# A change to a kernel

A Trainium2 kernel in raw Bass. Each change is traced through the code before it is run; then its result is given, and at the end why.

## The inputs

From the reference program:

~~~python
kernel_name = 'mk_xattn_ffn_d2_seqx_r8_659a2a'
~~~

The reference program's inputs, by name, type and shape:

~~~text
x: float32 [16, 56, 256]
ctx_2048: float32 [16, 1500, 256]
L0_xattn_Wq: float32 [256, 256]
L0_xattn_bq: float32 [256]
L0_xattn_Wkv: float32 [256, 512]
L0_xattn_bkv: float32 [512]
L0_xattn_Wp: float32 [256, 256]
L0_xattn_bp: float32 [256]
L0_ffn_gate_w: float32 [256, 32]
L0_ffn_wg: float32 [32, 256, 96]
L0_ffn_wu: float32 [32, 256, 96]
L0_ffn_wd: float32 [32, 96, 256]
L0_ffn_sg: float32 [256, 192]
L0_ffn_su: float32 [256, 192]
L0_ffn_sd: float32 [192, 256]
L1_xattn_decay: float32 []
L1_xattn_W_in: float32 [256, 256]
L1_xattn_b_in: float32 [256]
L1_xattn_W_out: float32 [256, 256]
L1_xattn_b_out: float32 [256]
L1_xattn_gamma: float32 [256]
L1_xattn_beta: float32 [256]
L1_ffn_router_w: float32 [8, 256]
L1_ffn_w1: float32 [8, 352, 256]
L1_ffn_w2: float32 [8, 256, 176]
~~~

## The kernel

This version passes the check below. Parts that the changes do not touch are left out, as marked.

~~~python
import math
from contextlib import ExitStack
import concourse.bass as bass
from concourse import mybir
BATCH, SEQ, DIM = 16, 56, 256
TOK = BATCH * SEQ
LCTX = 1500
NKEY = BATCH * LCTX
HEADS, HDIM = 16, 16
P = 128
NC = DIM // P
TT = 2 * SEQ
NTT = TOK // TT
HALF = TOK // 2
TPH = HALF // TT
KT = 125
# ... lines 17 to 19 left out
VGEN = 2 * GEN
CT = 24
CK = CT * KT
NCH = NKEY // CK
QB = P
NQB = TOK // QB
SB = 500
NPIECE = CK // SB
# ... lines 28 to 33 stand in the diff
HROWS = PARTS * HDIM
QROWS = HDIM + HROWS
SROWS = 6
MROWS = SROWS + HROWS
ROWS1 = 64
QUAD = 32
# ... lines 40 to 47 left out
BANK = 512
ROUND = 12582912.0
HALFWORD = 8388608.0 + 25600.0
OFFSET = 1024.0
QMAX = 127.0
EPS = 1e-5
LOG255 = math.log(255.0)
TINY = 1e-8
def build(nc, t):
    f32, bf16, f16 = mybir.dt.float32, mybir.dt.bfloat16, mybir.dt.float16
    ALU, ACT, AX = mybir.AluOpType, mybir.ActivationFunctionType, mybir.AxisListType
    pe, act, dve, pool, sp = nc.tensor, nc.scalar, nc.vector, nc.gpsimd, nc.sync
    ctx = ExitStack()
    stages = [ctx]
    def semaphore(name):
        return stages[-1].enter_context(nc.semaphore(name))
    def stage(program):
        with ExitStack() as own:
            stages.append(own)
            program()
            nc.all_engine_barrier()
            stages.pop()
    def two(name):
        return [semaphore(f"{name}{u}") for u in range(2)]
    def sbuf(st, name, shape, dt=f32):
        return st.enter_context(nc.sbuf_tensor(name, shape, dt))
    def psum(st, name, shape, dt=f32):
        return st.enter_context(nc.psum_tensor(name, shape, dt))
# ... lines 76 to 78 left out
    def dve_done(ins):
        ins.then_inc(dve_wrote, 1)
        dve.wait_ge(dve_wrote, 1).then_inc(dve_wrote, -1)
    def pool_done(ins):
        ins.then_inc(pool_wrote, 1)
        pool.wait_ge(pool_wrote, 1).then_inc(pool_wrote, -1)
# ... lines 85 to 87 left out
    NROWS = HEADS * QROWS
    k_rows = scratch("k_rows", (NROWS, NKEY), bf16)
    t_rows = scratch("t_rows", (SROWS, NBATCH, HEADS * TBATCH, KT), bf16)
    q_rows = scratch("q_rows", (NROWS, TOK), bf16)
    q_scale = scratch("q_scale", (TOK, HEADS), f32)
# ... lines 93 to 95 left out
    def token_tiles(x):
        return x.rearrange("(t p) d -> p t d", p=TT)
    def bcast(vec, n):
        return vec.rearrange("(a n) -> a n", a=1).to_broadcast([n, vec.shape[0]])
    def halves_of(w):
        return w.rearrange("(c p) n -> p c n", p=P)
    ident = sbuf(ctx, "ident", [P, P])
    ident_b = sbuf(ctx, "ident_b", [P, P], bf16)
    resid = sbuf(ctx, "resid", [TT, NTT, DIM])
# ... lines 105 to 108 left out
    av = sbuf(ctx, "av", [P, HALF])
    hT = sbuf(ctx, "hT", [P, NC, TOK])
    wp = sbuf(ctx, "wp", [P, NC, DIM])
    unit_max = sbuf(ctx, "unit_max", [QB, NQB, NCH * NPIECE])
# ... lines 113 to 120 stand in the diff
    vr = sbuf(key_st, "vr", [KT, CT, HDIM])
    vt0 = sbuf(key_st, "vt0", [KT, CT, HDIM], f16)
    e_home = sbuf(key_st, "e_home", [P, SLOTS, 2, HALF])
    less = sbuf(key_st, "less", [KT, QUAD], f16)
    sq = sbuf(key_st, "sq", [QB, NQB, HEADS])
    run_max = sbuf(key_st, "run_max", [QB, NQB])
    shift = sbuf(key_st, "shift", [QB, NQB])
    shift_parts = sbuf(key_st, "shift_parts", [QB, NQB, SROWS], bf16)
    decay = sbuf(key_st, "decay", [P, 1])
    vr_ld, vr_free, vt_ready = semaphore("vr_ld"), semaphore("vr_free"), semaphore("vt_ready")
# ... lines 131 to 138 stand in the diff
                               pattern=[[-1, P]], channel_multiplier=1).then_inc(ident_ready, 1)
# ... lines 140 to 146 stand in the diff
            sp.dma_start(resid[:, :, :], token_tiles(t["x"])).then_inc(x_landed, 16)
        pool_program()
        dve_program()
        pe_program()
        sp_program()
    constants()
    class LayerNorm:
# ... lines 154 to 159 left out
        def on_dve(self):
            for i in range(NTT):
                last = dve.bn_stats(self.stats[:, i, :], self.x[:, i, :])
            dve_done(last)
            for i in range(NTT):
                last = dve.bn_aggr(self.mv[:, i, :], self.stats[:, i, :])
            dve_done(last)
            dve.tensor_scalar(self.std[:, :], self.mv[:, :, 1], EPS, None, ALU.add).then_inc(self.var_ready, 1)
            dve.wait_ge(self.std_ready, 1).then_inc(self.std_ready, -1)
            dve_done(dve.reciprocal(self.std[:, :], self.std[:, :]))
            for i in range(NTT):
                last = dve.tensor_scalar(self.h[:, i, :], self.x[:, i, :], self.mv[:, i, 0:1], self.std[:, i:i + 1],
                                         ALU.subtract, ALU.mult)
            return last
        def on_act(self):
            act.wait_ge(self.var_ready, 1).then_inc(self.var_ready, -1)
            act.activation(self.std[:, :], self.std[:, :], ACT.Sqrt).then_inc(self.std_ready, 1)
    def transpose_tokens(h, ps):
        for c in range(NC):
            for i in range(NTT):
# ... lines 180 to 188 stand in the diff
            for c in range(NC):
# ... lines 190 to 295 stand in the diff
    VCOLS = CT * HDIM // 2
    def load_queries(h, y):
        sp.wait_ge(q1_free[y], 1).then_inc(q1_free[y], -1)
        for i in range(PARTS):
            lo = ROWS1 + i * HDIM
            sp.dma_start(q1[y][lo:lo + HDIM, :], q_rows[bass.ds(h * QROWS, HDIM), :]).then_inc(q1_ld[y], 16)
# ... lines 302 to 305 left out
    def load_first(h, j, u):
        sp.wait_ge(k1_free[u], 1).then_inc(k1_free[u], -1)
        sp.dma_start(k1[u][ROWS1:ROWS1 + HROWS, 0:CK],
                     k_rows[bass.ds(h * HROWS + DIM, HROWS), bass.ds(j * CK, CK)]).then_inc(k1_ld[u], 16)
# ... lines 310 to 320 left out
    def load_values(h, j):
        groups = CT // VGEN
# ... lines 323 to 346 left out
    def scaled_values(h, half):
        if half == 0:
            pool.wait_ge(vr_ld, 16).then_inc(vr_ld, -16)
        part = vr[:, half * VTILES:(half + 1) * VTILES, :]
# ... lines 351 to 359 left out
    def keys_and_values():
        st = ExitStack()
        home = e_home[:, :, :, :].rearrange("p s g n -> p (s g n)")
        cx = [home[:, u * NC * GK:(u + 1) * NC * GK].rearrange("p (c n) -> p c n", c=NC) for u in range(3)]
        lo = 3 * NC * GK
        wkv = home[:, lo:lo + NC * 2 * DIM].rearrange("p (c n) -> p c n", c=NC)
        lo += NC * 2 * DIM
        vb = [home[0:KT, lo:lo + VGEN * DIM].rearrange("p (h t d) -> p h t d", h=HEADS, d=HDIM),
# ... lines 368 to 400 stand in the diff
                                   "scales_ready", "home_free"))
        s_full, s_free, t_copied, t_out = (semaphore(n) for n in ("s_full", "s_free", "t_copied", "t_out"))
        wkv_landed, bk_landed, bv_landed, bias_ready = (
            semaphore(n) for n in ("wkv_landed", "bk_landed", "bv_landed", "k_bias_ready"))
        cx_ld, cx_free = ([semaphore(f"{n}{u}") for u in range(3)] for n in ("cx_ld", "cx_free"))
        k_full, k_free, v_full, v_free = (semaphore(n) for n in ("k_full", "k_free", "v_full", "v_free"))
        v_ready, v_kept, v_out, v_seen = semaphore("v_ready"), semaphore("v_kept"), two("v_out"), semaphore("v_seen")
# ... lines 408 to 411 left out
        mid_ready, low_ready = semaphore("mid_ready"), semaphore("low_ready")
# ... lines 413 to 418 stand in the diff
            return parts[n % 4][:, :, 0:DIM].rearrange("p t (h d) -> p t h d", d=HDIM)
        def part(i, n):
            return parts[n % 4][:, :, DIM:].rearrange("p t (h r) -> p t h r", r=HROWS)[:, :, :, i * HDIM:(i + 1) * HDIM]
# ... lines 422 to 433 left out
        class Count:
            def __init__(self):
                self.used = 0
            def next(self):
                self.used += 1
                return self.used % 2
# ... lines 440 to 455 stand in the diff
                    load_ctx(n + 3)
                if n % 2 == 1:
# ... lines 458 to 460 left out
                                 vb[g % 2][:, :, :, :].rearrange("p h t d -> p h (t d)")).then_inc(v_out[g % 2], 16)
# ... lines 462 to 467 stand in the diff
            sp.wait_ge(v_out[1], 16).then_inc(v_out[1], -16)
        def pe_program():
            def project(n, p, piece):
# ... lines 471 to 476 left out
                halves = ((psk[m % 2], 0), (psv[m % 2], DIM))
# ... lines 478 to 484 stand in the diff
                        if i == 1:
# ... lines 486 to 488 left out
            turned = Count()
            def turn(n, lo, piece):
                if in_stage(n) and lo == 0:
                    pe.wait_ge(low_ready, 1).then_inc(low_ready, -1)
                for i in range(lo, lo + 2):
                    if in_stage(n):
                        ps = pst[turned.next()]
                        pe.wait_ge(turn_free, 1).then_inc(turn_free, -1)
# ... lines 497 to 499 left out
                        last.then_inc(rows_full, 1)
                    if i < GEN - 1:
                        piece(2 * lo + 2 + i - lo)
            def turn_scales(batch, piece=None):
                for r in range(PARTS):
# ... lines 505 to 508 left out
                    pe.wait_ge(turn_free, 1).then_inc(turn_free, -1)
                    flat = t_parts[batch % 2][:, r, :, :].rearrange("p h t -> p (h t)")
                    for b in range(TB):
                        last = pe.transpose(ps[:, b, 0:KT], flat[:, b::TB], ident_b[0:KT, 0:KT])
                    last.then_inc(rows_full, 1)
            def pieces(n):
                def piece(b):
                    if not in_stage(n) or b >= NQB:
                        return
                    if b == 0:
                        pe.wait_ge(rows_kept, 1).then_inc(rows_kept, -1)
                    pe.wait_ge(s_free, 1).then_inc(s_free, -1)
                    pe.matmul(first_bank(n, b)[:, 0:GK], q0[:, b * QB:(b + 1) * QB],
# ... lines 522 to 528 stand in the diff
                pe.wait_ge(shift_ready, 1).then_inc(shift_ready, -1)
                for i, lo in enumerate((0, 4)):
                    pe.wait_ge(s_free, 1).then_inc(s_free, -1)
                    for b in range(lo, min(lo + 4, NQB)):
                        last = pe.matmul(ps1[i][0:SROWS, (b - lo) * QB:(b - lo + 1) * QB], shift_parts[:, b, :],
# ... lines 534 to 541 left out
            def spread_tops():
                pe.wait_ge(v_most_ready, 1).then_inc(v_most_ready, -1)
                for c in range(NC):
                    last = pe.matmul(turned_tops[:, c * P:(c + 1) * P], v_wide[:, c, :], ident[:, :], start=True, stop=True)
                last.then_inc(v_all_ready, 1)
# ... lines 547 to 555 stand in the diff
                piece = pieces(n - 1)
# ... lines 557 to 571 left out
            pe.wait_ge(s_free, 4).then_inc(s_free, -4)
            pe.wait_ge(k_free, 2).then_inc(k_free, -2)
            pe.wait_ge(turn_free, 2).then_inc(turn_free, -2)
        def dve_program():
# ... lines 576 to 590 left out
            def maximum(n, b):
# ... lines 592 to 597 left out
                else:
                    dve_done(top)
                    dve.sem_inc(s_free, 1)
                    dve.sem_inc(rows_used, 1)
            def value_top(n, half):
# ... lines 603 to 607 left out
                dve.tensor_reduce(top, vg, axis=AX.X, op=ALU.max, apply_absolute_value=True).then_inc(top_done, 1)
            def value_seen(n, half):
                dve.wait_ge(top_done, 1).then_inc(top_done, -1)
                if n % TOPS == TOPS - 1:
                    cols = slice(half * P, (half + 1) * P)
                    lo, to = ((0, TOPS + 1), (1, 0))[n // TOPS % 2]
                    most = v_amax[:, cols] if n == NGEN - 1 else v_tops[:, to, cols]
                    tops = v_tops[:, lo:lo + TOPS + 1, cols]
                    dve_done(dve.tensor_reduce(most, tops.rearrange("p s c -> p c s"), axis=AX.X, op=ALU.max))
                if half == 1 and n % 2 == 1:
                    dve.sem_inc(v_seen, 1)
# ... lines 619 to 633 stand in the diff
            dve_done(dve.scalar_tensor_tensor(bias[:, :], bias_part[1], ident[0:PARTS, 1:2], bias[:, :],
                                              ALU.mult, ALU.add))
            dve_done(dve.memset(ones[:, :], 1.0))
            dve.scalar_tensor_tensor(bias[:, :], bias_part[2], ident[0:PARTS, 2:3], bias[:, :],
# ... lines 638 to 644 stand in the diff
                dve.sem_inc(q1_free[u], 1)
                dve.sem_inc(q2_free[u], 1)
# ... lines 647 to 652 stand in the diff
                maximum(n - 4, 4 * p + 1)
                dve.wait_ge(k_full, 1).then_inc(k_full, -1)
                dve.tensor_reduce(amax[m % 2][:, :, :], keys_of(m), axis=AX.X, op=ALU.max, apply_absolute_value=True)\
# ... lines 656 to 658 left out
                scale = tiles_of(k_scale, n, 2 * p, 2)
                scale_wait()
                dve.tensor_scalar(scale, amax[m % 2][:, :, :], 1.0 / QMAX, TINY, ALU.mult, ALU.max).then_inc(scale_step, 1)
# ... lines 662 to 666 left out
                dve.reciprocal(inv, scale).then_inc(scale_step, 1)
# ... lines 668 to 698 left out
        def pool_program():
# ... lines 700 to 721 left out
            def low_part(n):
                pool.wait_ge(mid_ready, 1).then_inc(mid_ready, -1)
                pool.tensor_tensor(part(2, n), by_head(rest[n % 2]), part(1, n), ALU.subtract).then_inc(low_ready, 1)
# ... lines 725 to 736 stand in the diff
                    .then_inc(kq_ready, 1)
# ... lines 738 to 757 left out
        def act_program():
# ... lines 759 to 773 left out
            def copy_rows(n, i):
# ... lines 775 to 779 left out
                copied = act.activation(rows[u][:, :, i * KT:(i + 1) * KT], pst[copied_turns.next()][:, :, 0:KT], ACT.Copy)
# ... lines 781 to 788 left out
            def copy_scales(batch):
                if batch > 0:
                    act.wait_ge(t_out, 16 * SROWS).then_inc(t_out, -16 * SROWS)
                for r in range(PARTS):
                    act.wait_ge(rows_full, 1).then_inc(rows_full, -1)
# ... lines 794 to 796 left out
                    act.sem_inc(turn_free, 1)
# ... lines 798 to 801 left out
            def high_part(n):
                act.wait_ge(kq_ready, 1).then_inc(kq_ready, -1)
                act.activation(part(0, n), by_head(kq[n % 2]), ACT.Copy).then_inc(high_ready, 1)
            def mid_part(n):
                act.wait_ge(rest_ready, 1).then_inc(rest_ready, -1)
# ... lines 807 to 816 stand in the diff
                    if batch_of(n - 4) is None:
# ... lines 818 to 826 left out
                if in_stage(n - 1):
# ... lines 828 to 833 stand in the diff
                    copy_rows(n - 3, i)
# ... lines 835 to 840 stand in the diff
                    act.sem_inc(chunk_stored, 1)
# ... lines 842 to 845 left out
            act.wait_ge(rows_used, 2).then_inc(rows_used, -2)
# ... lines 847 to 857 left out
    LAST = (HEADS - 1) % (P // HDIM) * HDIM
    SPREAD = {(NCH - 2, 4): (0, 0), (NCH - 2, 12): (0, 1), (NCH - 1, 4): (1, 0), (NCH - 1, 12): (1, 1)}
    LAG = 5
    QUART = HALF // 2
# ... lines 862 to 869 left out
    def attention():
        st = ExitStack()
# ... lines 872 to 898 left out
        ps1 = [psA[:, i, :] for i in range(4)]
        psp = psA[0:TT, :, :].rearrange("p b (i n) -> p (b i) n", n=DIM)
# ... lines 901 to 905 left out
        e_wrote = semaphore("e_wrote")
        s2_ready, s1_ready, s1_free = (semaphore(n) for n in ("s2_ready", "s1_ready", "s1_free"))
        pair_ready = semaphore("pair_ready")
        z_landed, raw_landed, raw_free, wp_landed, wp_last_landed, bp_landed = (
            semaphore(n) for n in ("z_landed", "raw_landed", "raw_free", "wp_landed", "wp_last_landed", "bp_landed"))
        z_ready, z_spread, scales_turned, wp_ready, wp_scaled, heads_ready = (
            semaphore(n) for n in ("z_ready", "z_spread", "scales_turned", "wp_ready", "wp_scaled", "heads_ready"))
        fold_ready, z_folded, av_folded, last_ready = (
            semaphore(n) for n in ("fold_ready", "z_folded", "av_folded", "last_ready"))
# ... lines 915 to 922 left out
        class Turn:
            def __init__(self):
                self.used, self.banks = 0, 4
            def next(self):
                self.used += 1
                return ps1[self.used % self.banks]
# ... lines 929 to 949 left out
        def sp_program():
# ... lines 951 to 972 left out
            def load_sums_half(c):
                rows = P if c == 0 else LAST
# ... lines 975 to 1029 left out
        def pe_program():
# ... lines 1031 to 1049 left out
            def score_pair(i, u, y):
                rows = slice(ROWS1, ROWS1 + MROWS)
# ... lines 1052 to 1055 left out
            def piece(n, y):
# ... lines 1057 to 1059 left out
                rows = slice(ROWS1, ROWS1 + HROWS)
# ... lines 1061 to 1112 left out
            def sum_values(u, half):
                pe.wait_ge(vt_ready, 1).then_inc(vt_ready, -1)
                flat = vt[u][:, :, :].rearrange("p t d -> p (t d)")
# ... lines 1116 to 1125 left out
            def spread_z(c, g):
                rows = P if c == 0 else LAST
# ... lines 1128 to 1133 left out
            def project(tiles):
                for i in tiles:
# ... lines 1136 to 1138 left out
                    for c in range(NC):
                        rows = P if c == 0 else LAST
                        pe.matmul(psp[:, i, :], hT[0:rows, c, i * TT:(i + 1) * TT], wp[0:rows, c, :],
                                  start=False, stop=False, skip_group_check=True)
            def project_last():
# ... lines 1144 to 1154 left out
                for i in range(NTT):
                    rows = slice(i // TPH * QUAD, i // TPH * QUAD + HDIM)
# ... lines 1157 to 1537 left out
        def on_pe(self, hT, used=None):
# ... lines 1539 to 1592 left out
        def on_act(self):
            ffn = self.ffn
            for h, x, n, g in self.halves():
                act.wait_ge(self.gate_full, 1).then_inc(self.gate_full, -1)
                act.activation(ffn.gate[0:n, :], ffn.ps_gate[0:n, 0:HALF], ACT.Silu).then_inc(self.gate_ready, 1)
                if h == 0:
                    act.wait_ge(self.comb_turned, 1).then_inc(self.comb_turned, -1)
                    act.activation(self.combT[:, :], ffn.ps_turn[0:self.rows, 0:TOK], ACT.Copy)\
                       .then_inc(self.comb_ready, 1)
        def on_dve(self):
            ffn = self.ffn
            for h, x, n, g in self.halves():
                dve.wait_ge(self.gate_ready, 1).then_inc(self.gate_ready, -1)
                dve.wait_ge(self.w_full, 1).then_inc(self.w_full, -1)
                dve_done(dve.tensor_tensor(ffn.weighted[h % 2][0:n, :], ffn.ps_w[0:n, 0:HALF], ffn.gate[0:n, :], ALU.mult))
                dve.sem_inc(self.w_read, 1)
                if h >= 2:
                    dve.wait_ge(self.dn_done, 1).then_inc(self.dn_done, -1)
                dve.wait_ge(self.up_full, 1).then_inc(self.up_full, -1)
                dve.tensor_tensor(ffn.hid[h % 2][0:n, :], ffn.ps_up[0:n, 0:HALF], ffn.weighted[h % 2][0:n, :], ALU.mult)\
                   .then_inc(self.hid_ready, 1)
            dve.wait_ge(self.dn_done, 2).then_inc(self.dn_done, -2)
            dve_done(dve.tensor_tensor(resid[:, :, :], resid[:, :, :], ffn.ps_down, ALU.add))
# ... lines 1616 to 1629 left out
        def on_dve(vals, mask):
            for i in range(NTT):
                last = dve.max(top[:, i, :], vals[:, i, :])
            dve_done(last)
            for i in range(NTT):
                last = dve.match_replace(out=marked[:, i, :], in_to_replace=top[:, i, :], in_values=vals[:, i, :],
                                         imm_value=-3.0e38)
            dve_done(last)
            dve_done(dve.tensor_tensor(mask[:, :, :], marked[:, :, pad:], vals[:, :, pad:], ALU.not_equal))
# ... lines 1639 to 1650 left out
        psp = psb[0:TT, :, :].rearrange("p b (i n) -> p (b i) n", n=DIM)
        psr = psb[0:TT, 3, :].rearrange("p (i n) -> p i n", n=BANK // NTT)
        norm = LayerNorm(st, resid, h, "0")
        top, choose = top_mask(st, "0", N_EXP0, PAD0)
        gw_landed = semaphore("gw_landed")
        h_ready, h_turned, hT_ready, gated = (semaphore(n) for n in ("h0_ready", "h0_turned", "hT0_ready", "gated0"))
        pad_ready, score_ready = semaphore("pad_ready"), semaphore("score_ready")
        def sp_program():
            sp.dma_start(gw[:, :, :], halves_of(t["L0_ffn_gate_w"])).then_inc(gw_landed, 16)
            experts.on_sp(t["gu0"], t["dn0"])
        def pool_program():
            experts.on_pool()
        def pe_program():
            pe.wait_ge(h_ready, 1).then_inc(h_ready, -1)
            transpose_tokens(h, ps).then_inc(h_turned, 1)
            pe.wait_ge(gw_landed, 16).then_inc(gw_landed, -16)
            pe.wait_ge(hT_ready, 1).then_inc(hT_ready, -1)
            project_tokens(hT, gw, psr, N_EXP0).then_inc(gated, 1)
            experts.on_pe(hT, used)
        def act_program():
            norm.on_act()
            act.wait_ge(pad_ready, 1).then_inc(pad_ready, -1)
            act.wait_ge(gated, 1).then_inc(gated, -1)
            act.activation(score[:, :, PAD0:], psr[:, :, 0:N_EXP0], ACT.Sigmoid).then_inc(score_ready, 1)
            experts.on_act()
# ... lines 1676 to 1706 left out
        psp = psb[0:TT, :, :].rearrange("p b (i n) -> p (b i) n", n=DIM)
        psr = psb[0:TT, 3, :].rearrange("p (i n) -> p i n", n=BANK // NTT)
# ... lines 1709 to 1713 left out
        h_ready, h_turned, hT_ready, routed = (semaphore(n) for n in ("h1_ready", "h1_turned", "hT1_ready", "routed"))
        diff_ready, exp_ready = semaphore("diff_ready"), semaphore("exp_ready")
        def sp_program():
            sp.dma_start(rw[:, :, :], halves_of(t["router_wT"])).then_inc(rw_landed, 16)
            sp.dma_start(gamma[:, :], bcast(t["L1_xattn_gamma"], TT)).then_inc(gb_landed, 16)
            sp.dma_start(beta[:, :], bcast(t["L1_xattn_beta"], TT)).then_inc(gb_landed, 16)
            experts.on_sp(t["gu1"], t["dn1"], used)
# ... lines 1721 to 1727 left out
        def pe_program():
            pe.wait_ge(sel_ready, 1).then_inc(sel_ready, -1)
            for i in range(NTT):
                last = pe.matmul(psp[:, i, :], sel[:, i * TT:(i + 1) * TT], summary[:, :], start=True, stop=True)
            last.then_inc(summed, 1)
            pe.wait_ge(h_ready, 1).then_inc(h_ready, -1)
            transpose_tokens(h, ps).then_inc(h_turned, 1)
            pe.wait_ge(rw_landed, 16).then_inc(rw_landed, -16)
            pe.wait_ge(hT_ready, 1).then_inc(hT_ready, -1)
            project_tokens(hT, rw, psr, N_EXP1).then_inc(routed, 1)
            experts.on_pe(hT)
        def act_program():
            norm_z.on_act()
            norm_y.on_act()
            norm_1.on_act()
            act.wait_ge(diff_ready, 1).then_inc(diff_ready, -1)
            act.activation(diff[:, :, :], diff[:, :, :], ACT.Exp).then_inc(exp_ready, 1)
            experts.on_act()
# ... lines 1746 to 1777 left out
        st = ExitStack()
        h = sbuf(st, "h0", [TT, NTT, DIM])
        ps, psb = psum(st, "ps_a", [P, 4, BANK]), psA
# ... lines 1781 to 1783 left out
        first, second = Experts(st, "0", N_ALL0, F0, ffn), Experts(st, "1", N_EXP1, F1, ffn)
# ... lines 1785 to 1832 left out
~~~

## The check

Each version is built for the chip and then run in the instruction-level simulator with its race detector on. The run must end, and the outputs must be finite and agree with the reference within bounds. A version can fail by a data race, a semaphore race, a deadlock, NaN or inf, wrong values, a read of memory that it has not written, or a refusal by the build. The simulator fills memory that was never written with NaN and refuses most reads of bytes that still belong to an earlier tile.

## Change 1, to the kernel above

~~~diff
--- before.py
+++ after.py
@@ -28,6 +28,7 @@
 SLOTS = 8
 TBATCH = 48
 STORED = 30
+QTURNS = (8, 9, 10, 12)
 TOPS = 4
 NBATCH = NKEY // (KT * TBATCH)
 PARTS = 3
@@ -113,8 +114,10 @@
     key_st = ExitStack()
     k_scale = sbuf(key_st, "k_scale", [KT, HEADS, NKEY // KT])
     k_inv = sbuf(key_st, "k_inv", [KT, NKEY // KT, HEADS])
-    k1 = [sbuf(key_st, f"k1_{u}", [ROWS1 + MROWS, CK + P - KT], bf16) for u in range(2)]
-    k2 = [sbuf(key_st, f"k2_{u}", [MROWS, CK + P - KT], bf16) for u in range(2)]
+    KHOME = 3008
+    k_home = sbuf(key_st, "k_home", [P, 4 * KHOME], bf16)
+    k1 = [k_home[0:ROWS1 + MROWS, u * KHOME:u * KHOME + CK + P - KT] for u in range(2)]
+    k2 = [k_home[0:MROWS, (2 + u) * KHOME:(2 + u) * KHOME + CK + P - KT] for u in range(2)]
     q1 = [sbuf(key_st, f"q1_{u}", [ROWS1 + MROWS, TOK], bf16) for u in range(2)]
     q2 = [sbuf(key_st, f"q2_{u}", [MROWS, TOK], bf16) for u in range(2)]
     sk = [sbuf(key_st, f"sk{u}", [KT, CT]) for u in range(2)]
@@ -131,8 +134,9 @@
     k1_ld, k1_free, k2_ld, k2_free, sk_ld, q1_ld, q1_free, q2_ld, q2_free = (
         two(n) for n in ("k1_ld", "k1_free", "k2_ld", "k2_free", "sk_ld", "q1_ld", "q1_free", "q2_ld", "q2_free"))
     shift_ready, shift_turned, q2_ready = (semaphore(n) for n in ("shift_ready", "shift_turned", "q2_ready"))
+    x_landed = semaphore("x_landed")
     def constants():
-        ident_ready, ident_b_ready, x_landed = semaphore("ident_ready"), semaphore("ident_b_ready"), semaphore("x_landed")
+        ident_ready, ident_b_ready = semaphore("ident_ready"), semaphore("ident_b_ready")
         def pool_program():
             pool_done(pool.memset(ident[:, :], 0.0))
             pool.affine_select(out=ident[:, :], in_=ident[:, :], compare_op=ALU.not_equal, fill=1.0, base=0,
@@ -140,7 +144,6 @@
         def dve_program():
             dve.wait_ge(ident_ready, 1).then_inc(ident_ready, -1)
             dve.tensor_copy(ident_b[:, :], ident[:, :]).then_inc(ident_b_ready, 1)
-            dve.wait_ge(x_landed, 16).then_inc(x_landed, -16)
         def pe_program():
             pe.wait_ge(ident_b_ready, 1).then_inc(ident_b_ready, -1)
         def sp_program():
@@ -180,9 +183,10 @@
                 last = pe.transpose(ps[:, 2 * c + i // TPH, (i % TPH) * TT:(i % TPH + 1) * TT],
                                     h[:, i, c * P:(c + 1) * P], ident[0:TT, 0:TT])
         return last
-    def copy_transposed(hT, ps):
+    def copy_transposed(hT, ps, on_act=False):
         for c in range(NC):
-            last = dve.tensor_copy(hT[:, c, :].rearrange("p (b n) -> p b n", b=2), ps[:, 2 * c:2 * c + 2, 0:HALF])
+            to, what = hT[:, c, :].rearrange("p (b n) -> p b n", b=2), ps[:, 2 * c:2 * c + 2, 0:HALF]
+            last = act.activation(to, what, ACT.Copy) if on_act else dve.tensor_copy(to, what)
         return last
     def project_tokens(hT, w, ps, width=DIM):
         for i in range(NTT):
@@ -190,106 +194,6 @@
                 last = pe.matmul(ps[:, i, 0:width], hT[:, c, i * TT:(i + 1) * TT], w[:, c, 0:width],
                                  start=(c == 0), stop=(c == NC - 1))
         return last
-    def queries():
-        st = ExitStack()
-        h = sbuf(st, "h", [TT, NTT, DIM])
-        wq = sbuf(st, "wq", [P, NC, DIM])
-        bq = sbuf(st, "bq", [TT, DIM])
-        q = sbuf(st, "q", [TT, NTT, DIM])
-        rest = sbuf(st, "q_rest", [TT, NTT, DIM])
-        amax = sbuf(st, "q_amax", [TT, NTT * HEADS])
-        scale = sbuf(st, "q_scale_sb", [TT, NTT * HEADS])
-        parts = sbuf(st, "q_parts", [TT, NTT, HEADS, QROWS], bf16)
-        rows = sbuf(st, "q_rows_sb", [P, NROWS // P, TOK], bf16)
-        ps = psum(st, "ps_q", [P, 4, BANK])
-        psp = ps[0:TT, :, :].rearrange("p b (i n) -> p (b i) n", n=DIM)
-        psr = [psum(st, f"ps_qrows{i}", [P, 2 * BANK], bf16) for i in range(4)]
-        wq_landed, bq_landed, q_stored = semaphore("wq_landed"), semaphore("bq_landed"), semaphore("q_stored")
-        h_ready, h_turned, hT_ready, q_ready = (
-            semaphore(n) for n in ("hq_ready", "hq_turned", "hTq_ready", "q_ready"))
-        parts_ready, pair_turned, pair_copied = (semaphore(n) for n in ("q_parts_ready", "q_turned", "q_copied"))
-        rows_ready, scale_ready = semaphore("q_rows_ready"), semaphore("q_scale_ready")
-        norm = LayerNorm(st, resid, h, "q")
-        NPAIR = NROWS // P
-        def sp_program():
-            sp.dma_start(wq[:, :, :], halves_of(t["L0_xattn_Wq"])).then_inc(wq_landed, 16)
-            sp.dma_start(bq[:, :], bcast(t["L0_xattn_bq"], TT)).then_inc(bq_landed, 16)
-            sp.wait_ge(scale_ready, 1).then_inc(scale_ready, -1)
-            sp.dma_start(token_tiles(q_scale), scale[:, :].rearrange("p (t h) -> p t h", h=HEADS))\
-              .then_inc(q_stored, 16)
-            sp.wait_ge(rows_ready, 1).then_inc(rows_ready, -1)
-            sp.dma_start(q_rows.rearrange("(b r) n -> r b n", r=P), rows[:, :, :]).then_inc(q_stored, 16)
-            sp.wait_ge(q_stored, 32).then_inc(q_stored, -32)
-        def act_program():
-            norm.on_act()
-        def pe_program():
-            pe.wait_ge(h_ready, 1).then_inc(h_ready, -1)
-            transpose_tokens(h, ps).then_inc(h_turned, 1)
-            pe.wait_ge(wq_landed, 16).then_inc(wq_landed, -16)
-            pe.wait_ge(hT_ready, 1).then_inc(hT_ready, -1)
-            project_tokens(hT, wq, psp).then_inc(q_ready, 1)
-            pe.wait_ge(parts_ready, 1).then_inc(parts_ready, -1)
-            flat = parts[:, :, :, :].rearrange("p t h r -> p t (h r)")
-            for b in range(NPAIR):
-                if b >= 4:
-                    pe.wait_ge(pair_copied, 1).then_inc(pair_copied, -1)
-                for i in range(NTT):
-                    last = pe.transpose(psr[b % 4][:, i * TT:(i + 1) * TT], flat[:, i, b * P:(b + 1) * P],
-                                        ident_b[0:TT, 0:TT])
-                last.then_inc(pair_turned, 1)
-            pe.wait_ge(pair_copied, 3).then_inc(pair_copied, -3)
-        def dve_program():
-            norm.on_dve().then_inc(h_ready, 1)
-            dve.wait_ge(h_turned, 1).then_inc(h_turned, -1)
-            copy_transposed(hT, ps).then_inc(hT_ready, 1)
-            dve.wait_ge(bq_landed, 16).then_inc(bq_landed, -16)
-            dve.wait_ge(q_ready, 1).then_inc(q_ready, -1)
-            dve_done(dve.tensor_tensor(q[:, :, :], psp, bq[:, :].rearrange("p (o n) -> p o n", o=1)
-                                       .to_broadcast([TT, NTT, DIM]), ALU.add))
-            flat = q[:, :, :].rearrange("p t n -> p (t n)")
-            groups = NTT * HEADS
-            xg = flat.rearrange("p (g d) -> p g d", d=HDIM)
-            def per_group(x):
-                return x[:, :].rearrange("p (g o) -> p g o", o=1).to_broadcast([TT, groups, HDIM])
-            dve_done(dve.tensor_scalar(flat, flat, 1.0 / math.sqrt(HDIM), None, ALU.mult))
-            dve_done(dve.tensor_reduce(amax[:, :], xg, axis=AX.X, op=ALU.max, apply_absolute_value=True))
-            dve_done(dve.tensor_scalar(scale[:, :], amax[:, :], 1.0 / QMAX, TINY, ALU.mult, ALU.max))
-            dve.sem_inc(scale_ready, 1)
-            dve_done(dve.reciprocal(amax[:, :], scale[:, :]))
-            dve_done(dve.tensor_tensor(xg, xg, per_group(amax), ALU.mult))
-            dve_done(dve.tensor_scalar(flat, flat, ROUND, ROUND, ALU.add, ALU.subtract))
-            qh = q[:, :, :].rearrange("p t (h d) -> p t h d", d=HDIM)
-            rh = rest[:, :, :].rearrange("p t (h d) -> p t h d", d=HDIM)
-            def part(i):
-                return parts[:, :, :, i * HDIM:(i + 1) * HDIM]
-            for i in range(NTT):
-                last = dve.tensor_copy(part(0)[:, i], qh[:, i])
-            dve_done(last)
-            dve_done(dve.tensor_tensor(xg, xg, per_group(scale), ALU.mult))
-            for i in range(NTT):
-                last = dve.tensor_copy(part(1)[:, i], qh[:, i])
-            dve_done(last)
-            for i in range(NTT):
-                last = dve.tensor_tensor(rh[:, i], qh[:, i], part(1)[:, i], ALU.subtract)
-            dve_done(last)
-            for i in range(NTT):
-                last = dve.tensor_copy(part(2)[:, i], rh[:, i])
-            dve_done(last)
-            for i in range(NTT):
-                last = dve.tensor_tensor(part(3)[:, i], rh[:, i], part(2)[:, i], ALU.subtract)
-            last.then_inc(parts_ready, 1)
-            for b in range(NPAIR):
-                dve.wait_ge(pair_turned, 1).then_inc(pair_turned, -1)
-                copied = dve.tensor_copy(rows[:, b, :], psr[b % 4][:, 0:TOK])
-                if b < NPAIR - 1:
-                    copied.then_inc(pair_copied, 1)
-            copied.then_inc(rows_ready, 1)
-        sp_program()
-        act_program()
-        pe_program()
-        dve_program()
-        st.close()
-    stage(queries)
     ctxT = t["ctxT"].rearrange("(c p) n -> p c n", p=P)
     NBLK = NROWS // P
     VTILES = CT // 2
@@ -368,33 +272,59 @@
               sbuf(st, "vb1", [KT, HEADS, VGEN, HDIM])]
         lo += VGEN * DIM
         kq = [home[0:KT, lo:lo + GEN * DIM].rearrange("p (t d) -> p t d", d=DIM), sbuf(st, "kq1", [KT, GEN, DIM])]
-        bk = sbuf(st, "bk", [PARTS, DIM])
         bv = sbuf(st, "bv", [KT, DIM])
-        bias = sbuf(st, "k_bias", [PARTS, DIM], bf16)
+        bk = kq[1][0:PARTS, 0:2, :].rearrange("p t n -> p (t n)")
+        bias = sbuf(st, "k_bias", [PARTS, 2 * DIM], bf16)
         ones = sbuf(st, "k_ones", [PARTS, KT], bf16)
         rest = [sbuf(st, f"krest{u}", [KT, GEN, DIM]) for u in range(2)]
         scaled = [sbuf(st, f"k_scaled{u}", [KT, 2, DIM]) for u in range(2)]
         amax = [sbuf(st, f"k_amax{u}", [KT, 2, HEADS]) for u in range(2)]
         parts = [sbuf(st, f"kparts{u}", [KT, GEN, NROWS], bf16) for u in range(4)]
-        bias_rest = rest[0][0:PARTS, 0, :]
-        bias_part = [parts[0][0:PARTS, i, 0:DIM] for i in range(PARTS)]
+        bias_rest = rest[0][0:PARTS, 0:2, :].rearrange("p t n -> p (t n)")
+        bias_part = [parts[0][0:PARTS, i, 0:2 * DIM] for i in range(PARTS)]
         rows = [sbuf(st, f"krows{u}", [P, NBLK, GK], bf16) for u in range(2)]
         warm = sbuf(st, "warm", [1, 1])
         v_tops = sbuf(st, "v_tops", [KT, TOPS + 2, DIM])
         q0 = sbuf(st, "q0", [HROWS, TOK], bf16)
-        t_parts = [sbuf(st, f"t_parts{u}", [KT, PARTS, HEADS, TBATCH], bf16) for u in range(2)]
+        TB = HEADS * TBATCH // P
+        PT = PARTS * HEADS * TBATCH
+        t_home = sbuf(st, "t_home", [P, PT + PARTS * TB * KT], bf16)
+        t_parts = [x.rearrange("p (r h t) -> p r h t", r=PARTS, h=HEADS) for x in (
+            sbuf(st, "t_parts0", [KT, PT], bf16)[:, :], t_home[0:KT, 0:PT])]
+        t_rows_sb = t_home[:, PT:].rearrange("p (r b k) -> p r b k", r=PARTS, k=KT)
         t_rest = sbuf(st, "t_rest", [KT, GEN, HEADS])
-        TB = HEADS * TBATCH // P
-        t_rows_sb = sbuf(st, "t_rows_sb", [P, PARTS, TB, KT], bf16)
+        GROUPS = NTT * HEADS
+        q = t_home[0:TT, 0:2 * NTT * DIM].bitcast(f32)
+        h = q.rearrange("p (t n) -> p t n", n=DIM)
+        kh = k_home
+        q_parts = kh[0:TT, 0:NTT * NROWS]
+        lo = NTT * NROWS
+        q_rows_sb = [kh[:, lo + u * TOK:lo + (u + 1) * TOK] for u in range(2)]
+        lo += 2 * TOK
+        wq = kh[:, lo:lo + 2 * NC * DIM].bitcast(f32).rearrange("p (c n) -> p c n", c=NC)
+        lo += 2 * NC * DIM
+        q_amax, q_sc = (kh[0:TT, lo + i * 2 * GROUPS:lo + (i + 1) * 2 * GROUPS].bitcast(f32) for i in range(2))
+        q0_in = sbuf(st, "q0_in", [TT, NTT, PARTS, HDIM], bf16)
+        norm = LayerNorm(st, resid, h, "q")
         ps_k = [psum(st, f"ps_k{i}", [P, BANK]) for i in range(2)]
         ps_v = [psum(st, f"ps_v{i}", [P, BANK]) for i in range(2)]
         psk, psv = ([x[0:KT, :].rearrange("p (t n) -> p t n", n=DIM) for x in banks] for banks in (ps_k, ps_v))
         tops_turned, turned_tops = ps_v[0][:, 0:NC * KT].rearrange("p (c k) -> p c k", k=KT), ps_v[1][0:KT, 0:DIM]
         v_most = sbuf(st, "v_most", [P, NC])
-        v_wide = sbuf(st, "v_wide", [P, NC, KT])
-        pst = [psum(st, f"ps_krows{i}", [P, NBLK, P], bf16) for i in range(2)]
-        ps1 = [psum(st, f"ps_first{i}", [QB, BANK]) for i in range(2)]
-        q0_landed, rows_kept, rows_used = (semaphore(n) for n in ("q0_landed", "rows_kept", "rows_used"))
+        v_wide = hT[:, :, 0:KT]
+        ps_q = psum(st, "ps_q", [P, 4, BANK])
+        pst = [ps_q[:, i, :].bitcast(bf16).rearrange("p (b k) -> p b k", k=P) for i in range(2)]
+        ps1 = [ps_q[:, 2 + i, :] for i in range(2)]
+        q0_turned = ps1[0].bitcast(bf16)[0:HROWS, 0:TOK]
+        psp = ps_q[0:TT, :, :].rearrange("p b (i n) -> p (b i) n", n=DIM)
+        wq_landed, h_ready, h_turned, hT_ready, q_ready, q_kept, q_stored, sc_ready, sc_stored = (
+            semaphore(n) for n in ("wq_landed", "hq_ready", "hq_turned", "hTq_ready", "q_ready", "q_kept", "q_stored",
+                                   "q_sc_ready", "q_sc_stored"))
+        ints_ready, qv_ready, qh_ready, qr_ready, qm_ready, ql_ready, q0_ready, q0_in_ready, q0_made = (
+            semaphore(n) for n in ("q_ints_ready", "q_values_ready", "q_high_ready", "q_rest_ready", "q_mid_ready",
+                                   "q_low_ready", "q0_ready", "q0_in_ready", "q0_made"))
+        q_copied = semaphore("q_copied")
+        rows_kept, rows_used = semaphore("rows_kept"), semaphore("rows_used")
         chunk_stored, sq_landed, decay_landed = (semaphore(n) for n in ("chunk_stored", "sq_landed", "decay_landed"))
         v_amax_ready, v_turned, v_most_ready, v_all_ready, v_inv_ready, scales_ready, home_free = (
             semaphore(n) for n in ("v_amax_ready", "v_turned", "v_most_ready", "v_all_ready", "v_inv_ready",
@@ -413,6 +343,12 @@
         parts_free, rows_full, turn_free, rows_copied = (
             semaphore(n) for n in ("parts_free", "rows_full", "turn_free", "rows_copied"))
         rows_out = two("rows_out")
+        def q_part(i):
+            return q_parts.rearrange("p (g r) -> p g r", r=QROWS)[:, :, i * HDIM:(i + 1) * HDIM]
+        def q_groups():
+            return q.rearrange("p (g d) -> p g d", d=HDIM)
+        def per_group(x):
+            return x.rearrange("p (g o) -> p g o", o=1).to_broadcast([TT, GROUPS, HDIM])
         def by_head(x):
             return x[:, :, :].rearrange("p t (h d) -> p t h d", d=HDIM)
         def ints(n):
@@ -440,16 +376,15 @@
         def sp_program():
             def load_ctx(n):
                 sp.dma_start(cx[n % 3][:, :, :], ctxT[:, :, n * GK:(n + 1) * GK]).then_inc(cx_ld[n % 3], 16)
+            sp.dma_start(bk[:, 0:DIM], bcast(t["L0_xattn_bkv"][0:DIM], PARTS)).then_inc(bk_landed, 16)
+            sp.dma_start(bk[:, DIM:], bcast(t["L0_xattn_bq"], PARTS)).then_inc(bk_landed, 16)
             sp.dma_start(wkv[:, :, :], halves_of(t["L0_xattn_Wkv"])).then_inc(wkv_landed, 16)
             load_ctx(0)
-            sp.dma_start(bk[:, :], bcast(t["L0_xattn_bkv"][0:DIM], PARTS)).then_inc(bk_landed, 16)
+            sp.dma_start(wq, halves_of(t["L0_xattn_Wq"])).then_inc(wq_landed, 16)
             sp.dma_start(bv[:, :], bcast(t["L0_xattn_bkv"][DIM:2 * DIM], KT)).then_inc(bv_landed, 16)
             load_ctx(1)
             load_ctx(2)
-            for i in range(PARTS):
-                sp.dma_start(q0[i * HDIM:(i + 1) * HDIM, :], q_rows[0:HDIM, :]).then_inc(q0_landed, 16)
             sp.dma_start(decay[:, :], bcast(t["L1_xattn_decay"], P)).then_inc(decay_landed, 16)
-            sp.dma_start(sq[:, :, :], q_scale.rearrange("(b p) h -> p b h", p=QB)).then_inc(sq_landed, 16)
             for n in range(NGEN):
                 sp.wait_ge(cx_free[n % 3], 1).then_inc(cx_free[n % 3], -1)
                 if n + 3 < NGEN:
@@ -462,6 +397,12 @@
                     if g == NGEN // 2 - 1:
                         sp.wait_ge(v_out[1 - g % 2], 16).then_inc(v_out[1 - g % 2], -16)
                         sp.sem_inc(home_free, 1)
+                if n == 5:
+                    sp.wait_ge(sc_ready, 1).then_inc(sc_ready, -1)
+                    sp.dma_start(token_tiles(q_scale), q_sc.rearrange("p (t h) -> p t h", h=HEADS)).then_inc(sc_stored, 16)
+                if n == 8:
+                    sp.wait_ge(sc_stored, 16).then_inc(sc_stored, -16)
+                    sp.dma_start(sq[:, :, :], q_scale.rearrange("(b p) h -> p b h", p=QB)).then_inc(sq_landed, 16)
                 if n == STORED + 1:
                     sp.wait_ge(chunk_stored, 1).then_inc(chunk_stored, -1)
                     load_first_chunk()
@@ -478,7 +419,7 @@
                 for i in range(2):
                     if in_stage(n):
                         tile = slice((2 * p + i) * KT, (2 * p + i + 1) * KT)
-                        pe.matmul(psk[m % 2][:, i, :], ones[:, :], bias[:, :], start=True, stop=False)
+                        pe.matmul(psk[m % 2][:, i, :], ones[:, :], bias[:, 0:DIM], start=True, stop=False)
                         for c in range(NC):
                             last = [pe.matmul(ps[:, i, :], cx[u][:, c, tile], wkv[:, c, lo:lo + DIM],
                                               start=(c == 0 and lo > 0), stop=(c == NC - 1)) for ps, lo in halves]
@@ -522,7 +463,31 @@
                               rows[n % 2][0:HROWS, DIM // P, :], start=True, stop=True, tile_position=(0, 0))\
                       .then_inc(s_full, 1)
                 return piece
-            pe.wait_ge(q0_landed, 48).then_inc(q0_landed, -48)
+            def project_queries():
+                pe.wait_ge(wq_landed, 16).then_inc(wq_landed, -16)
+                pe.wait_ge(hT_ready, 1).then_inc(hT_ready, -1)
+                for i in range(NTT):
+                    pe.matmul(psp[:, i, :], ones[:, 0:TT], bias[:, DIM:], start=True, stop=False)
+                    for c in range(NC):
+                        last = pe.matmul(psp[:, i, :], hT[:, c, i * TT:(i + 1) * TT], wq[:, c, :], start=False,
+                                         stop=(c == NC - 1))
+                last.then_inc(q_ready, 1)
+            def turn_first_queries():
+                pe.wait_ge(s_free, 1).then_inc(s_free, -1)
+                pe.wait_ge(q0_in_ready, 1).then_inc(q0_in_ready, -1)
+                for i in range(NTT):
+                    last = pe.transpose(q0_turned[:, i * TT:(i + 1) * TT],
+                                        q0_in[:, i, :, :].rearrange("p r d -> p (r d)"), ident_b[0:TT, 0:TT])
+                last.then_inc(q0_made, 1)
+            def turn_queries(b):
+                if b == 0:
+                    pe.wait_ge(ql_ready, 1).then_inc(ql_ready, -1)
+                ps = pst[turned.next()].rearrange("p b k -> p (b k)")
+                pe.wait_ge(turn_free, 1).then_inc(turn_free, -1)
+                for i in range(NTT):
+                    last = pe.transpose(ps[:, i * TT:(i + 1) * TT], q_parts[:, i * NROWS + b * P:i * NROWS + (b + 1) * P],
+                                        ident_b[0:TT, 0:TT])
+                last.then_inc(rows_full, 1)
             pe.wait_ge(bias_ready, 1).then_inc(bias_ready, -1)
             pe.wait_ge(wkv_landed, 16).then_inc(wkv_landed, -16)
             def shift_rows():
@@ -547,9 +512,21 @@
             no_piece = pieces(-1)
             for n in range(NGEN):
                 piece = pieces(n - 4)
+                if n == 4:
+                    pe.wait_ge(q0_ready, 1).then_inc(q0_ready, -1)
                 for p in range(2):
                     project(n, p, piece)
                     turn(n - 3, 2 * p, piece)
+                    if (n, p) == (0, 1):
+                        pe.wait_ge(h_ready, 1).then_inc(h_ready, -1)
+                        transpose_tokens(h, ps_q).then_inc(h_turned, 1)
+                    if (n, p) == (1, 0):
+                        project_queries()
+                    if (n, p) == (3, 0):
+                        turn_first_queries()
+                if n in QTURNS:
+                    for b in range(2):
+                        turn_queries(QTURNS.index(n) * 2 + b)
                 if in_stage(n - 3) and batch_of(n - 3) is not None:
                     turn_scales(batch_of(n - 3))
             for n in range(NGEN - 3, NGEN):
@@ -619,15 +596,29 @@
             def largest_values():
                 dve.wait_ge(v_turned, 1).then_inc(v_turned, -1)
                 dve_done(dve.tensor_reduce(v_most[:, :], tops_turned, axis=AX.X, op=ALU.max))
-                dve.tensor_copy(v_wide[:, :, :], v_most[:, :].rearrange("p (c o) -> p c o", o=1).to_broadcast([P, NC, KT]))\
+                dve.tensor_copy(v_wide, v_most[:, :].rearrange("p (c o) -> p c o", o=1).to_broadcast([P, NC, KT]))\
                    .then_inc(v_most_ready, 1)
             def value_scales():
                 dve.wait_ge(v_all_ready, 1).then_inc(v_all_ready, -1)
                 dve_done(dve.tensor_scalar(v_scale[:, :], turned_tops, 1.0 / QMAX, TINY, ALU.mult, ALU.max))
                 dve.reciprocal(v_inv[:, :], v_scale[:, :]).then_inc(v_inv_ready, 1)
-            dve.wait_ge(bk_landed, 16).then_inc(bk_landed, -16)
-            dve_done(dve.tensor_copy(bias_part[0], bk[:, :]))
-            dve_done(dve.tensor_tensor(bias_rest, bk[:, :], bias_part[0], ALU.subtract))
+            def query_scales():
+                dve.wait_ge(q_kept, 1).then_inc(q_kept, -1)
+                dve.sem_inc(s_free, 2)
+                dve_done(dve.tensor_reduce(q_amax, q_groups(), axis=AX.X, op=ALU.max, apply_absolute_value=True))
+                dve_done(dve.tensor_scalar(q_sc, q_amax, 1.0 / QMAX, TINY, ALU.mult, ALU.max))
+                dve.sem_inc(sc_ready, 1)
+                dve_done(dve.reciprocal(q_amax, q_sc))
+            def query_ints():
+                dve_done(dve.tensor_tensor(q_groups(), q_groups(), per_group(q_amax), ALU.mult))
+                dve_done(dve.tensor_scalar(q_part(0), q_groups(), ROUND, ROUND, ALU.add, ALU.subtract))
+                dve.sem_inc(ints_ready, 1)
+                first = q_parts.rearrange("p (t x) -> p t x", t=NTT)[:, :, 0:HDIM]
+                dve.tensor_copy(q0_in[:, :, :, :], first.rearrange("p t (o d) -> p t o d", o=1)
+                                .to_broadcast([TT, NTT, PARTS, HDIM])).then_inc(q0_in_ready, 1)
+            dve.wait_ge(bk_landed, 32).then_inc(bk_landed, -32)
+            dve_done(dve.tensor_copy(bias_part[0], bk))
+            dve_done(dve.tensor_tensor(bias_rest, bk, bias_part[0], ALU.subtract))
             dve_done(dve.tensor_copy(bias_part[1], bias_rest))
             dve_done(dve.tensor_tensor(bias_part[2], bias_rest, bias_part[1], ALU.subtract))
             dve_done(dve.tensor_scalar(bias[:, :], bias_part[0], ident[0:PARTS, 0:1], None, ALU.mult))
@@ -638,7 +629,8 @@
                                      ALU.mult, ALU.add).then_inc(bias_ready, 1)
             dve_done(dve.memset(v_tops[:, 0, :], 0.0))
             dve.sem_inc(k_free, 2)
-            dve.sem_inc(s_free, 2)
+            dve.wait_ge(x_landed, 16).then_inc(x_landed, -16)
+            norm.on_dve().then_inc(h_ready, 1)
             for u in range(2):
                 dve.sem_inc(k1_free[u], 1)
                 dve.sem_inc(k2_free[u], 1)
@@ -647,6 +639,15 @@
             dve.sem_inc(vr_free, 1)
             for m in range(2 * NGEN):
                 n, p = divmod(m, 2)
+                if m == 4:
+                    query_scales()
+                if m == 5:
+                    query_ints()
+                if m == 7:
+                    dve.wait_ge(q0_made, 1).then_inc(q0_made, -1)
+                    dve_done(dve.tensor_copy(q0[:, :], q0_turned))
+                    dve.sem_inc(s_free, 1)
+                    dve.sem_inc(q0_ready, 1)
                 maximum(n - 4, 4 * p)
                 if m > 0:
                     scaled_keys(m - 1)
@@ -725,12 +726,22 @@
             pool.memset(less[:, 0:QUAD - 3], 0.0)
             pool.memset(less[:, QUAD - 2:], 0.0)
             pool.memset(less[:, QUAD - 3:QUAD - 2], -1.0)
-            for u in range(2):
-                pool_done(pool.memset(k2[u][:, CK:], 0.0))
-                pool_done(pool.memset(k1[u][ROWS1:, CK:], 0.0))
             pool.wait_ge(bv_landed, 16).then_inc(bv_landed, -16)
             for n in range(NGEN):
                 q4, r4 = by_head(kq[n % 2]), by_head(rest[n % 2])
+                if n == 2:
+                    pool.wait_ge(ints_ready, 1).then_inc(ints_ready, -1)
+                    pool.tensor_tensor(q_groups(), q_part(0), per_group(q_sc), ALU.mult).then_inc(qv_ready, 1)
+                if n == 4:
+                    pool.wait_ge(qh_ready, 1).then_inc(qh_ready, -1)
+                    pool.tensor_tensor(q_groups(), q_groups(), q_part(1), ALU.subtract).then_inc(qr_ready, 1)
+                if n == 6:
+                    pool.wait_ge(qm_ready, 1).then_inc(qm_ready, -1)
+                    pool.tensor_tensor(q_part(3), q_groups(), q_part(2), ALU.subtract).then_inc(ql_ready, 1)
+                if n == STORED - 4:
+                    for u in range(2):
+                        pool_done(pool.memset(k2[u][:, CK:], 0.0))
+                        pool_done(pool.memset(k1[u][ROWS1:, CK:], 0.0))
                 add_bias(n)
                 pool.wait_ge(kr_ready, 1).then_inc(kr_ready, -1)
                 pool.tensor_tensor(q4, ints(n), per_head(tiles_of(k_scale, n, 0, GEN), GEN), ALU.mult)\
@@ -807,10 +818,35 @@
                 act.activation(part(1, n), by_head(rest[n % 2]), ACT.Copy).then_inc(mid_ready, 1)
             v_copied = semaphore("v_copied")
             copied_turns = Count()
+            def keep_queries():
+                act.wait_ge(q_ready, 1).then_inc(q_ready, -1)
+                for b in range(4):
+                    kept = act.activation(h[:, 2 * b:2 * b + 2, :], psp[:, 2 * b:2 * b + 2, :], ACT.Copy,
+                                          scale=1.0 / math.sqrt(HDIM))
+                kept.then_inc(v_copied, 1)
+                act.wait_ge(v_copied, 1).then_inc(v_copied, -1)
+                act.sem_inc(q_kept, 1)
+                act.sem_inc(turn_free, 2)
+            def copy_queries(b):
+                u = b % 2
+                if b >= 2:
+                    act.wait_ge(q_stored, 16).then_inc(q_stored, -16)
+                act.wait_ge(rows_full, 1).then_inc(rows_full, -1)
+                act.activation(q_rows_sb[u], pst[copied_turns.next()].rearrange("p b k -> p (b k)")[:, 0:TOK], ACT.Copy)\
+                   .then_inc(q_copied, 1)
+                act.wait_ge(q_copied, 1).then_inc(q_copied, -1)
+                act.sem_inc(turn_free, 1)
+                act.dma_start(q_rows[b * P:(b + 1) * P, :], q_rows_sb[u]).then_inc(q_stored, 16)
             act.sem_inc(v_free, 2)
-            act.sem_inc(turn_free, 2)
             act.sem_inc(parts_free, 4)
+            norm.on_act()
             for n in range(NGEN + 4):
+                if n == 5:
+                    act.wait_ge(qv_ready, 1).then_inc(qv_ready, -1)
+                    act.activation(q_part(1), q_groups(), ACT.Copy).then_inc(qh_ready, 1)
+                if n == 6:
+                    act.wait_ge(qr_ready, 1).then_inc(qr_ready, -1)
+                    act.activation(q_part(2), q_groups(), ACT.Copy).then_inc(qm_ready, 1)
                 if in_stage(n - 2) and n - 2 < NGEN - 1:
                     mid_part(n - 2)
                 if in_stage(n - 4):
@@ -828,6 +864,8 @@
                     high_part(n - 1)
                 if n - 2 == NGEN - 1:
                     mid_part(n - 2)
+                if n == 1:
+                    keep_queries()
                 if in_stage(n):
                     keep_values(n, 1)
                 for i in range(2, 4) if in_stage(n - 3) else ():
@@ -835,6 +873,14 @@
                 if in_stage(n - 3) and batch_of(n - 3) is not None:
                     store_rows(n - 3)
                     copy_scales(batch_of(n - 3))
+                if n == 0:
+                    act.wait_ge(h_turned, 1).then_inc(h_turned, -1)
+                    copy_transposed(hT, ps_q, on_act=True).then_inc(hT_ready, 1)
+                if n in QTURNS:
+                    for b in range(2):
+                        copy_queries(QTURNS.index(n) * 2 + b)
+                if n == QTURNS[-1] + 2:
+                    act.wait_ge(q_stored, 32).then_inc(q_stored, -32)
                 if in_stage(n):
                     values_kept(n, 1)
                 if n == STORED:
~~~

### Trace

1. The hunks in order.
 - `QTURNS = (8, 9, 10, 12)`.
 - `k_home [128, 12032]` bf16 replaces the four k1/k2 tiles.
 - `x_landed` moves out of `constants`, and its wait moves with it.
 - `copy_transposed` gains an ACT form.
 - The stage `queries` is removed.
 - Setup of `keys_and_values`: `bk` in `kq[1]`, a bias of 512 columns, `t_home`, `q`/`h` over it, query tiles over `k_home`, `v_wide` over `hT`, `ps_q` of 4 banks, new semaphores.
 - SP: the loads, plus the q_scale store and reload at n = 5 and 8.
 - PE: `project_queries`, `turn_first_queries`, `turn_queries`.
 - DVE: `query_scales`, `query_ints`, the q0 copy.
 - Pool: three query steps, and the tail memsets moved to n = 26.
 - ACT: `keep_queries`, `copy_queries` with DMAs on `q_stored`, two casts, `copy_transposed`.

2. Sizes. NROWS = 16·64 = 1024, NTT = 8, TT = 112. In `k_home`: `q_parts` 0–8191, `q_rows_sb` 8192–9983 (two of 896), `wq` 9984–11007, `q_amax` and `q_sc` to 11520, below 12032. The fp32 views start at even bf16 columns, so at multiples of 4 bytes. `t_home` has 2304 + 3·6·125 = 4554 columns and `q` takes 4096. Everything fits.

3. PSUM: `ps_k` 2, `ps_v` 2 and `ps_q` 4 make 8 banks. `pst[i]` is one bank as bf16, 8·128 = 1024 columns. `ps1` is banks 2 and 3. `q0_turned` is 896 bf16 columns, 1792 bytes of one bank. The total is exactly the memory.

4. Bias. Two DMAs raise `bk_landed` and DVE waits for 32, all of both. `bk` lies in `kq[1]`, which Pool first writes at n = 1 behind `kr_ready` from DVE, after DVE's bias steps. `bias[:, DIM:]` is the query bias, spread over `ones[:, 0:TT]` with `start=True`; each tile's group ends before the next opens in that bank. Closed.

5. Is there a cycle at the start? DVE runs `norm.on_dve()` before its loop, with ACT's `norm.on_act()` also before its loop. PE at (0,1) waits `h_ready`, transposes into `ps_q` and raises `h_turned`; ACT at the end of n = 0 copies to `hT`; PE at (1,0) waits `hT_ready` and projects; ACT at n = 1 keeps the queries. DVE needs `q_kept` only at m = 4. ACT's n = 1 needs `high_part(0)`, hence generation 0 of the keys, which DVE scales at m ≤ 2. No cycle in the printed lines.

6. Are banks handed over? `turn_free` rises by 2 after ACT has waited for its own last copy through `v_copied`. DVE raises `s_free` by 2 after `q_kept`. PE's first `turn` is at n = 3. `turn_first_queries` takes one of the two, DVE returns it after copying q0, then raises `q0_ready`; PE waits for that at n = 4 before the first piece. Two credits are again present. `v_copied` is shared with the value copies; whether one of those is pending at `keep_queries` rests on left-out lines.

7. The in-place query chain. DVE `ints_ready` (m = 5) → Pool n = 2 writes `q` → ACT n = 5 casts part 1 → Pool n = 4 subtracts → ACT n = 6 casts part 2 → Pool n = 6 writes part 3 and raises `ql_ready` → PE n = 8. Pool at n = 4 waits for ACT to begin n = 5. ACT's n = 4 asks for `high_part(3)` (Pool n = 3) and `copy_rows(1)`, behind PE's `turn(1)` and `low_ready` of generation 1. Where Pool calls `low_part` is left out; with the stages printed for ACT, `mid_part(1)` comes at ACT n = 3, which leaves room. No deadlock is shown.

8. The first head. `q0_in` copies columns 0–15 of each token tile, head 0's integers, three times; transposed it gives 48 rows, as the three old loads of `q_rows[0:HDIM, :]` did. Values agree.

9. Turn order. PE at n does `turn(n - 3)`, then the queries, then scales; ACT does rows, scales, then queries. These differ only if a scale batch ends at n − 3 = 5, 6, 7 or 9. The psum pairs hold 2 tiles for each of two p, so GEN is 4 and 48 tiles end at generation 11, n = 14. The bank counts match.

10. Reuse of `k_home`. `k2[0][:, CK:]` is columns 9016–9018, inside `q_rows_sb[0]`. Pool clears them at n = 26, after ACT has waited for the stores at n = 14, through `mid_ready`. The chunk load waits for `chunk_stored`, which ACT raises at n = 30. `t_rows_sb` is written by ACT at n = 14, after `ql_ready` via PE. Closed.

11. SP at n = 5 stores `q_sc` with `sc_stored`, and at n = 8 waits 16 before reading it back: one DMA, one wait. Closed.

12. `copy_queries`. The store is `act.dma_start(q_rows[b * P:(b + 1) * P, :], q_rows_sb[u]).then_inc(q_stored, 16)`, the reuse wait `act.wait_ge(q_stored, 16).then_inc(q_stored, -16)` for b ≥ 2. Trips at n = 8: b = 0 issues from slot 0, b = 1 from slot 1, neither waits. At n = 9, b = 2 waits for 16 and then overwrites slot 0. Which increments can meet that wait?

13. Up to 32 can arrive, 16 from each of two DMAs in flight on one semaphore. The Trainium skill's DMA page states that completion is not FIFO per issuing engine, and that two DMAs sharing one semaphore can satisfy a wait through the later one's increments; it asks for one semaphore per in-flight slot. So store 1 can meet the wait meant for store 0. Being issued on the same ACT queue does not order them.

14. Does anything else order store 0 before b = 2? Between them lie `rows_full`, `q_copied` and the row work of n = 9; none waits for a DMA on `q_rows_sb[0]`. At b = 3 one 16 has been taken and stores 1 and 2 are in flight, so the ambiguity repeats there. Only the last wait, for 32, covers everything outstanding. Elsewhere in this stage, stores in two slots use a pair, such as `v_out[g % 2]` and `two("rows_out")`.

15. Weighing. The fault met first is the wait of b = 2: a semaphore race on `q_stored`, present by structure. Its consequence, ACT rewriting `q_rows_sb[0]` while store 0 still reads it, is a data race on the same bytes, and second. The other aliases close on printed lines except the two left-out places named. The forecast is a semaphore race reported at `q_stored`; the remaining doubt is whether same-queue DMAs are treated as ordered.

Verdict before the run: it fails with a semaphore race (chance of passing: 14 in 100).

### Result

The version failed with a semaphore race.

~~~text
SemaphoreRace: Activation (I-7664) waits for semaphore $138 q_stored >= 16, which can be met by Activation (I-7629) (incremented it to 16) and also by Activation (I-7634) (incremented it to 32): on hardware the wait may pass after either.
~~~

## Trying a fix

Steps 12 to 14 found this fault: the message's wait for `q_stored >= 16` is the reuse wait in `copy_queries`, likely at b = 2. The increments to 16 and 32 belong to stores 0 and 1. A repair can count each slot of `q_rows_sb` separately.

~~~diff
--- before.py
+++ after.py
@@ -318,11 +318,11 @@
         q0_turned = ps1[0].bitcast(bf16)[0:HROWS, 0:TOK]
         psp = ps_q[0:TT, :, :].rearrange("p b (i n) -> p (b i) n", n=DIM)
-        wq_landed, h_ready, h_turned, hT_ready, q_ready, q_kept, q_stored, sc_ready, sc_stored = (
-            semaphore(n) for n in ("wq_landed", "hq_ready", "hq_turned", "hTq_ready", "q_ready", "q_kept", "q_stored",
+        wq_landed, h_ready, h_turned, hT_ready, q_ready, q_kept, sc_ready, sc_stored = (
+            semaphore(n) for n in ("wq_landed", "hq_ready", "hq_turned", "hTq_ready", "q_ready", "q_kept",
                                    "q_sc_ready", "q_sc_stored"))
         ints_ready, qv_ready, qh_ready, qr_ready, qm_ready, ql_ready, q0_ready, q0_in_ready, q0_made = (
             semaphore(n) for n in ("q_ints_ready", "q_values_ready", "q_high_ready", "q_rest_ready", "q_mid_ready",
                                    "q_low_ready", "q0_ready", "q0_in_ready", "q0_made"))
-        q_copied = semaphore("q_copied")
+        q_copied, q_stored = semaphore("q_copied"), two("q_stored")
         rows_kept, rows_used = semaphore("rows_kept"), semaphore("rows_used")
         chunk_stored, sq_landed, decay_landed = (semaphore(n) for n in ("chunk_stored", "sq_landed", "decay_landed"))
@@ -831,5 +831,5 @@
                 u = b % 2
                 if b >= 2:
-                    act.wait_ge(q_stored, 16).then_inc(q_stored, -16)
+                    act.wait_ge(q_stored[u], 16).then_inc(q_stored[u], -16)
                 act.wait_ge(rows_full, 1).then_inc(rows_full, -1)
                 act.activation(q_rows_sb[u], pst[copied_turns.next()].rearrange("p b k -> p (b k)")[:, 0:TOK], ACT.Copy)\
@@ -837,5 +837,5 @@
                 act.wait_ge(q_copied, 1).then_inc(q_copied, -1)
                 act.sem_inc(turn_free, 1)
-                act.dma_start(q_rows[b * P:(b + 1) * P, :], q_rows_sb[u]).then_inc(q_stored, 16)
+                act.dma_start(q_rows[b * P:(b + 1) * P, :], q_rows_sb[u]).then_inc(q_stored[u], 16)
             act.sem_inc(v_free, 2)
             act.sem_inc(parts_free, 4)
@@ -881,5 +881,6 @@
                         copy_queries(QTURNS.index(n) * 2 + b)
                 if n == QTURNS[-1] + 2:
-                    act.wait_ge(q_stored, 32).then_inc(q_stored, -32)
+                    for u in range(2):
+                        act.wait_ge(q_stored[u], 16).then_inc(q_stored[u], -16)
                 if in_stage(n):
                     values_kept(n, 1)
~~~

Each semaphore now has one store in flight, and the next on its slot is issued only after the wait has taken its 16. Each slot makes four stores: three reuse waits and one last wait at n = 14 take all four, so both counts end at zero. The patch needs one more semaphore, which should fit. The main risk is a second fault in left-out lines, such as another user of `v_copied`, that this race hid. Chance of passing: 84 in 100.

The patched version passed the check.

The run confirms that one semaphore per slot clears the reported race and that no other fault stops the check; the patched version was not run on a chip. The patch cures the fault: every reuse wait now counts its own slot's store, and two stores may still be in flight. It costs one more semaphore. The guess that the wait is that of b = 2 rests on left-out lines only for the instruction's number.

## Why change 1 failed

The deciding rule is in the Trainium skill's DMA page, and the message agrees: completion is not FIFO per issuing engine, and with two DMAs in flight sharing one semaphore a wait for 16 can be satisfied through the later one's increments. Before the change, `queries` stored all of `rows` in one DMA, reused no slot, and waited for 32, the sum of its two stores.

A chip could be harmed too: increments of both stores may fill the count while store 0 still reads, and ACT would overwrite rows bound for `q_rows`. That corruption was not run.

The trace in hindsight. The forecast was right, and steps 12 to 14 decided it. The final count of the failing version holds as well: eight stores give 128, the six waits from b = 2 to b = 7 take 96, and 32 remain. The second fault named in step 15 has the same cause, and the patched version's pass shows no report of it. Steps 4, 6, 7, 9 and 10 lean on left-out lines (`kr_ready`, the `v_copied` uses, the `low_part` call, `batch_of`); the patched version's pass, which keeps those lines, settles their doubts for the check only. The failing run's message settles the doubt left in step 15: the checker does not treat these two DMAs of one queue as ordered.

To carry over. When a change adds a two-slot staging buffer stored by DMA, check each slot's reuse wait: it is sound if it waits for the full increment on a semaphore that only that slot's store increments, or if it counts the full increments of every store that can then be in flight on its semaphore. Two stores in flight on one semaphore make a wait for 16 ambiguous, even when issued from the same engine.
